# A change to a kernel

A Trainium2 kernel in raw Bass. Each change is traced through the code before it is run; then its result is given, and at the end why.

## The inputs

From the reference program:

~~~python
kernel_name = 'mk_adaln_ffn_d1_seqx_r8_1f7107'
~~~

The reference program's inputs, by name, type and shape:

~~~text
x: float32 [32, 32, 256]
itok_B_1_198: int32 [32]
L0_cond_weights: float32 [200, 32, 32]
L0_ffn_gate_w: float32 [256, 8]
L0_ffn_w1: float32 [8, 256, 1024]
L0_ffn_b1: float32 [8, 1024]
L0_ffn_w2: float32 [8, 1024, 256]
L0_ffn_b2: float32 [8, 256]
L0_ffn_wd: float32 [8, 256, 32]
L0_ffn_wu: float32 [8, 32, 256]
L0_ffn_sw1: float32 [256, 1024]
L0_ffn_sb1: float32 [1024]
L0_ffn_sw2: float32 [1024, 256]
L0_ffn_sb2: float32 [256]
L0_ffn_swd: float32 [256, 32]
L0_ffn_swu: float32 [32, 256]
~~~

## The kernel

This version passes the check below. Parts that the changes do not touch are left out, as marked.

~~~python
from contextlib import ExitStack
import concourse.bass as bass
from concourse import mybir
F32 = mybir.dt.float32
F32R = mybir.dt.float32r
BF16 = mybir.dt.bfloat16
I32 = mybir.dt.int32
U32 = mybir.dt.uint32
ALU = mybir.AluOpType
ACT = mybir.ActivationFunctionType
AX_X = mybir.AxisListType.X
P = 128
B, C, D = 32, 32, 256
T = B * C
NT = T // P
SPT = P // C
E, K = 8, 2
H = 4 * D
RANK = 32
CAP = int(T * 1.25 / E)
SLOTS = K * CAP
SHARED_SCALE = 0.2
KD = D // P
NF = H // P
HT = NF + 1
HALF = T // 2
HTILES = HALF // P
QUARTER = HALF // 2
QTILES = QUARTER // P
EARLY = HTILES + QTILES
LAST = E + 2
ROW = D + 4
VALUES = 3
ST = (SLOTS + P - 1) // P
ST_ROWS = [min(P, SLOTS - s * P) for s in range(ST)]
CHUNKS = 4
LATE_LO = 1
FC = H // CHUNKS
FT = NF // CHUNKS
FEW = 2 * P + P // 4
STEP = P // 8
COUNT_AT = 4
MAP_AT = 2
TOKENS_AFTER = (3, 4, 5, 6)
ROWS_FROM = E // 2
STEPS_AT = (2, 4)
SIZES = [FEW - STEP * sum(r >= s for s in STEPS_AT) for r in range(E)]
WARM_UP = 6
ON_DVE, ON_ACT, ON_POOL = ((1, 0), (1, 1), (0, 0)), ((0, 3), (0, 2), (1, 3)), ((0, 1), (1, 2))
OUT_OF_REACH = -1.0e30
PAST_END = float(1 << 20)
N_BIAS1, N_SBIAS1 = E * NF, NF
N_BIAS = N_BIAS1 + N_SBIAS1
LOW = 3 * RANK
LOW_GATE = LOW + 2 * E
def build(nc, x, itok, cond_w, gate_w, w1, b1, w2, b2, wd, wu, sw1, sb1, sw2, sb2, swd, swu, out, slot_rows, cond_rows):
    with ExitStack() as ctx:
        def sb(name, shape, dt=F32):
            return ctx.enter_context(nc.sbuf_tensor(name, shape, dt))
        def bank(name):
            return ctx.enter_context(nc.psum_tensor(name, [P, 512], F32))
        def sem(name):
            return ctx.enter_context(nc.semaphore(name))
        hid_ps = [bank(f"hid_ps{i}") for i in range(3)]
        y_ps = [bank(f"y_ps{i}") for i in range(2)]
        turn_ps = [bank(f"turn_ps{i}") for i in range(2)]
        row_ps = bank("row_ps")
        ident = sb("ident", [P, P])
        before = sb("before", [P, P], BF16)
# ... lines 70 to 108 left out
        at_place = sb("at_place", [P, NT, K, P], F32R)
# ... lines 110 to 113 left out
        slot_src = sb("slot_src", [P, E, ST], I32)
# ... lines 115 to 119 left out
        warm_act = sb("warm_act", [P, 1])
# ... lines 121 to 124 left out
        base = sb("base", [P, NT, D])
        xct_h = sb("xct_h", [P, KD, T], F32R)
        xct_l = sb("xct_l", [P, KD, T], F32R)
# ... lines 128 to 133 left out
        y_t = sb("y_t", [P, KD, SLOTS])
        y_flat = y_t[:, :, :].rearrange("p k n -> p (k n)")
        keyed = y_flat[:, 0:NT * K * E * ST].rearrange("p (t k e s) -> p t k e s", t=NT, k=K, e=E)
        y_row = sb("y_row", [P, ST, D])
        w1_raw = sb("w1_raw", [P, KD, H])
        wd_raw = sb("wd_raw", [P, KD, RANK])
# ... lines 140 to 145 left out
        w2_h = [sb(f"w2_h{i}", [P, NF, D], F32R) for i in range(2)]
        w2_l = [sb(f"w2_l{i}", [P, NF, D], F32R) for i in range(2)]
        wu_s = [sb(f"wu_s{i}", [P, D], F32R) for i in range(2)]
        gelu_f = sb("gelu_f", [P, 3, HALF])
        scores = token_row[0:2 * E, :, :].rearrange("p t f -> p (t f)")[:, 0:T]
        xct_f = base[:, :, :].rearrange("p t f -> p (t f)").rearrange("p (k n) -> p k n", k=KD)
        cond_t = gelu_f[0:C, :, :].rearrange("p r n -> p (r n)")[:, 0:C * B]
        hid_h = sb("hid_h", [P, NF, HALF], F32R)
        hid_l = sb("hid_l", [P, NF, HALF], F32R)
        low_s = sb("low_s", [P, HALF], F32R)
        itok_in = sem("itok_in")
        x_loaded = [sem(f"x_loaded{h}") for h in range(2)]
        gate_in = sem("gate_in")
        biases_in = sem("biases_in")
        w1_in = sem("w1_in")
        wd_in = sem("wd_in")
        w2_in = sem("w2_in")
# ... lines 163 to 165 left out
        slots_in = [sem(f"slots_in{i}") for i in range(2)]
# ... lines 167 to 169 left out
        combined = sem("combined")
# ... lines 171 to 186 left out
        low_ready = sem("low_ready")
# ... lines 188 to 206 left out
        map_made = sem("map_made")
        used_known = sem("used_known")
        w1_hi = sem("w1_hi")
        w1_lo = sem("w1_lo")
        wd_hi = sem("wd_hi")
        wd_lo = sem("wd_lo")
        w2_hi = sem("w2_hi")
        w2_lo = sem("w2_lo")
        wu_hi = sem("wu_hi")
        wu_lo = sem("wu_lo")
        hid_made = sem("hid_made")
        hid_gelu = sem("hid_gelu")
        hid_split = sem("hid_split")
        y_made = sem("y_made")
        base_done = sem("base_done")
        sums_back = sem("sums_back")
        y_copied = sem("y_copied")
        y_turned = sem("y_turned")
        y_weighted = sem("y_weighted")
        slots_turned = sem("slots_turned")
        slots_hi = sem("slots_hi")
        slots_lo = sem("slots_lo")
        side_math = sem("side_math")
        slots_sided = sem("slots_sided")
        x_v = x.rearrange("b c f -> (b c) f").rearrange("(t p) f -> p t f", p=P)
        out_v = out[0:T, :].rearrange("(t p) f -> p t f", p=P)
        spare_v = out[T:T + SLOTS, :].rearrange("(p j) f -> p j f", p=64)
        cond_v = cond_w.rearrange("s c d -> s (c d)")
        cond_dc = cond_g[:, :].rearrange("b (c d) -> b d c", c=C)
        diag_v = cond_t.rearrange("c (d t g) -> c g t d", d=C, g=SPT)
        sw1_v = sw1.rearrange("(k p) f -> p k f", p=P)
        swd_v = swd.rearrange("(k p) r -> p k r", p=P)
        sw2_v = sw2.rearrange("(t p) f -> p t f", p=P)
        x_rows = slot_rows.rearrange("a b -> (a b)")[0:T * D].rearrange("(t f) -> t f", f=D)
        x_rows_v = x_rows.rearrange("(t p) f -> p t f", p=P)
        w1_v = w1.rearrange("e (k p) f -> e p k f", p=P)
        w2_v = w2.rearrange("e (t p) f -> e p t f", p=P)
        wd_v = wd.rearrange("e (k p) r -> e p k r", p=P)
        def hid_count(u, j):
            return u * HT + (j + 1)
        def diag_part(half, g):
            d = slice(half * (C // 2), (half + 1) * (C // 2))
            return cond_diag[g * C:(g + 1) * C, :, g * C + d.start:g * C + d.stop], diag_v[:, g, :, d]
        def hid_before(v):
            return v * HT
        def wd_pair(v, par):
# ... lines 253 to 259 left out
        def hid_ring(u):
            return [hid_ps[2], y_ps[1], y_ps[0], hid_ps[0], hid_ps[1], turn_ps[1]] if u == 0 else hid_ps
        def hid_bank(u, j):
            return row_ps if u == 1 and j == 0 else hid_ring(u)[j % len(hid_ring(u))]
        token_bank = [hid_bank(0, j) for j in TOKENS_AFTER]
        rows_bank = [y_ps[0], y_ps[1], row_ps]
        rows_tiles = [ST - 1] + list(range(ST - 1))
        TURNED_AT = 2
        def y_before(v):
            return EARLY + sum(KD if e < ROWS_FROM else ST for e in range(v - 2))
        block = ctx.enter_context(nc.Block())
        @block.sync
        def _(sp):
            at_rank = {}
            def load_first(v):
                if v == 1:
                    sp.wait_ge(order_known, 1)
                if v <= E:
                    e = at_rank[v] = sp.value_load(order[0:1, v - 1:v], min_val=0, max_val=E - 1)
                sp.wait_ge(w1_lo, v * CHUNKS)
                sp.dma_start(w1_raw[:, :, :], w1_v[e] if v <= E else sw1_v).then_inc(w1_in, 16)
                sp.wait_ge(wd_lo, v)
                sp.dma_start(wd_raw[:, :, :], wd_v[e] if v <= E else swd_v).then_inc(wd_in, 16)
                sp.wait_ge(wu_lo, v)
                for g in range(3):
                    sp.dma_start(wu_raw[g * RANK:(g + 1) * RANK, :], wu[e] if v <= E else swu).then_inc(wu_in, 16)
                sp.dma_start(wu_raw[LOW:LOW + 2, :],
                             (b2[e] if v <= E else sb2).partition_broadcast(2)).then_inc(wu_in, 16)
            def load_second(v):
                sp.wait_ge(w2_lo, v * CHUNKS)
                sp.dma_start(w2_raw[:, :, :], w2_v[at_rank[v]] if v <= E else sw2_v).then_inc(w2_in, 16)
            sp.dma_start(itok_col[:, :], itok.rearrange("(b a) -> b a", a=1)).then_inc(itok_in, 16)
            sp.dma_start(x_in[:, 0:HTILES, :], x_v[:, 0:HTILES, :]).then_inc(x_loaded[0], 16)
            sp.dma_start(gate_raw[:, :, :], gate_w.rearrange("(k p) e -> p k e", p=P)).then_inc(gate_in, 16)
            sp.dma_start(wd_raw[:, :, :], swd_v).then_inc(wd_in, 16)
            sp.wait_ge(cond_in, 16)
            sp.dma_start(x_in[:, HTILES:NT, :], x_v[:, HTILES:NT, :]).then_inc(x_loaded[1], 16)
            sp.dma_start(w1_raw[:, :, 0:H // 2], sw1_v[:, :, 0:H // 2]).then_inc(w1_in, 16)
            sp.dma_start(w1_raw[:, :, H // 2:H], sw1_v[:, :, H // 2:H]).then_inc(w1b_in, 16)
            sp.dma_start(w2_raw[:, :, :], sw2_v).then_inc(w2_in, 16)
            for g in range(3):
                sp.dma_start(wu_raw[g * RANK:(g + 1) * RANK, :], swu).then_inc(wu_in, 16)
            sp.wait_ge(rows_zero, 1)
            sp.dma_start(wu_raw[LOW:LOW + 2, :], sb2.partition_broadcast(2)).then_inc(wu_in, 16)
            for h in range(2):
                sp.wait_ge(rows_copied, (h + 1) * NT // 4)
                half = slice(h * HTILES, (h + 1) * HTILES)
                sp.dma_start(x_rows_v[:, half, :], token_row[:, half, :]).then_inc(x_rows_out[h], 16)
            load_first(1)
            load_second(1)
            sp.wait_ge(empty_made, 1)
            sp.dma_start(spare_v, empty_row[0:64, :].unsqueeze(1).to_broadcast([64, SLOTS // 64, D])).then_inc(spare_out, 16)
            sp.wait_ge(x_loaded[1], 16)
            sp.dma_start(out_v[:, EARLY:NT, :], x_in[:, EARLY:NT, :]).then_inc(base_out, 16)
            sp.wait_ge(base_done, HTILES)
            sp.dma_start(out_v[:, 0:HTILES, :], base[:, 0:HTILES, :]).then_inc(base_out, 16)
            load_first(2)
            load_second(2)
            sp.wait_ge(base_done, EARLY)
            sp.dma_start(out_v[:, HTILES:EARLY, :], base[:, HTILES:EARLY, :]).then_inc(base_out, 16)
            for v in range(3, E + 2):
                load_first(v)
                load_second(v)
            sp.wait_ge(spare_out, 16)
            sp.wait_ge(combined, 16 * ST * E)
            sp.dma_start(base[:, EARLY:NT, :], out_v[:, EARLY:NT, :]).then_inc(sums_back, 16)
            for t in range(EARLY, NT):
                sp.wait_ge(base_done, t + 1)
                sp.dma_start(out_v[:, t:t + 1, :], base[:, t:t + 1, :]).then_inc(base_out, 16)
            sp.wait_ge(base_out, 16 * (3 + QTILES))
        @block.gpsimd
        def _(pool):
# ... lines 332 to 341 left out
            pool.iota(rank_of[:, :, :], pattern=[[0, NT], [-1, E]], base=E, channel_multiplier=0,
                      allow_small_or_imprecise_dtypes=True).then_inc(consts, 1)
            pool.wait_ge(consts, 2)
            pool.affine_select(out=before[:, :], in_=ones[:, :], compare_op=ALU.is_gt, fill=0.0, base=0,
# ... lines 346 to 356 left out
            pool.iota(row_of[:, :, :], pattern=[[1, E], [0, E]], base=0, channel_multiplier=0,
                      allow_small_or_imprecise_dtypes=True).then_inc(consts, 1)
            pool.iota(col_of[:, :, :], pattern=[[0, E], [1, E]], base=0, channel_multiplier=0,
                      allow_small_or_imprecise_dtypes=True).then_inc(consts, 1)
            def wd_hi_part(v, par):
                if v >= 2:
                    pool.wait_ge(hid_made, hid_before(v))
                pool.wait_ge(wd_in, 16 * (v + 1))
                pool.tensor_copy(wd_pair(v, par)[0], wd_raw[:, :, :].unsqueeze(2).to_broadcast(
                    [P, KD, 3, RANK])).then_inc(wd_hi, 1)
            def wu_hi_part(v, par):
                if v >= 2:
                    pool.wait_ge(y_made, y_before(v))
                pool.wait_ge(wu_in, 64 * (v + 1))
                pool.tensor_copy(wu_s[par][:, :], wu_raw[:, :]).then_inc(wu_hi, 1)
            def gather(e, par):
                if e >= 2:
                    pool.wait_ge(slots_turned, (e - 1) * KD)
                for s in range(ST):
                    n = ST_ROWS[s]
                    pool.indirect_dma_start(
                        out=slot_in[par][0:n, s, :], out_offset=None, in_=x_rows,
                        in_offset=bass.IndirectOffsetOnAxis(ap=slot_src[0:n, e, s:s + 1].bitcast(U32),
                                                            axis=0)).then_inc(slots_in[par], 16)
            def combine(e, par):
                pool.wait_ge(y_weighted, e * ST + 1)
                if e > 0:
                    pool.wait_ge(combined, e * (16 * ST))
                for i, s in enumerate(rows_tiles if e >= ROWS_FROM else range(ST)):
                    n = ST_ROWS[s]
                    if i > 0:
                        pool.wait_ge(y_weighted, e * ST + i + 1)
                    pool.indirect_dma_start(
                        out=out, out_offset=bass.IndirectOffsetOnAxis(ap=slot_tok[0:n, e, s:s + 1].bitcast(U32), axis=0),
                        in_=y_row[0:n, s, :], in_offset=None,
                        compute_op=ALU.add).then_inc(combined, 16)
            wd_hi_part(0, 0)
            pool.wait_ge(wd_hi, 1)
# ... lines 395 to 429 left out
                for i, s in enumerate(STEPS_AT):
                    ins = pool.tensor_scalar(steps_down[:, i, :], rank_at[:, :], float(s), float(STEP), ALU.is_ge, ALU.mult)
                ins.then_inc(rank_ready, 1)
            rank_experts()
            wd_hi_part(1, 1)
            wu_hi_part(1, 1)
            pool.wait_ge(slots_sided, 1)
            for h in range(2):
                pool.wait_ge(x_rows_out[h], 16)
            gather(0, 0)
            pool.wait_ge(slots_in[0], 16 * ST)
            gather(1, 1)
            def period(e, par):
                if e + 2 < E:
                    gather(e + 2, par)
                wd_hi_part(e + 2, par)
                wu_hi_part(e + 2, par)
                if e == 1:
                    pool.wait_ge(base_out, 48)
                    pool.wait_ge(spare_out, 16)
                if e > 0:
                    combine(e - 1, 1 - par)
# ... lines 452 to 455 left out
        def _(act):
# ... lines 457 to 459 left out
            def w1_chunk(v, par, c):
                if c == 0:
                    act.wait_ge(w1_in, 16 * (v + 1))
                act.activation(w1_h[par][:, :, c * FC:(c + 1) * FC], w1_raw[:, :, c * FC:(c + 1) * FC],
                               ACT.Copy).then_inc(w1_hi, 1)
            def w2_chunk(v, par, c):
                if c == 0:
                    act.wait_ge(w2_in, 16 * (v + 1))
                    if v >= 2:
                        act.wait_ge(y_made, y_before(v))
                act.activation(w2_h[par][:, c * FT:(c + 1) * FT, :], w2_raw[:, c * FT:(c + 1) * FT, :],
                               ACT.Copy).then_inc(w2_hi, 1)
# ... lines 472 to 486 left out
            def copy_rows(b):
                act.wait_ge(rows_made, b + 1)
                act.activation(token_row[:, 2 * b:2 * b + 2, :],
                               token_bank[b][:, :].rearrange("p (t f) -> p t f", t=2), ACT.Copy).then_inc(rows_copied, 1)
# ... lines 491 to 500 left out
            def gelu_tile(u, j, n, bias):
                act.wait_ge(hid_made, made_count(u, j))
                if u == 1 and j == 0:
                    act.wait_ge(y_made, HTILES)
                if u == 0 and j < 3:
                    pass
                else:
                    act.wait_ge(hid_split, hid_count(u, j) - 3)
                src = hid_bank(u, j)
                if j == 0:
                    act.activation(gelu_f[2 * RANK:3 * RANK, 0, 0:n], src[2 * RANK:3 * RANK, 0:n], ACT.Gelu)
                    act.activation(low_s[0:LOW, 0:n], src[0:LOW, 0:n], ACT.Gelu).then_inc(hid_gelu, 1)
                else:
                    act.activation(gelu_f[:, j % 3, 0:n], src[:, 0:n], ACT.Gelu, bias=bias(j - 1))
                    act.activation(hid_h[:, j - 1, 0:n], src[:, 0:n], ACT.Gelu, bias=bias(j - 1)).then_inc(hid_gelu, 1)
            def slots_hi_part():
                for k in range(KD):
                    act.activation(xs_h[:, k, :], turn_ps[k][:, 0:SLOTS], ACT.Copy).then_inc(slots_hi, 1)
            shared_bias = lambda f: bias_t[:, N_BIAS1 + f:N_BIAS1 + f + 1]
            for j in range(HT):
# ... lines 521 to 528 left out
                    act.activation(used_raw[:, :, :], turn_ps[0][:, NT * K * E:(NT + 1) * K * E].rearrange(
                        "p (k e) -> p k e", k=K), ACT.Copy).then_inc(used_copied, 1)
            for b in range(NT // 2):
                copy_rows(b)
            act.wait_ge(centred, 1)
            act.activation(expd[:, :, :], expd[:, :, :], ACT.Exp).then_inc(expd_made, 1)
            for j in range(HT):
                gelu_tile(1, j, QUARTER, shared_bias)
            for c in range(CHUNKS):
                w1_chunk(1, 1, c)
            for c in range(CHUNKS):
                w2_chunk(1, 1, c)
                if c == 0:
                    act.wait_ge(slots_turned, KD)
                    slots_hi_part()
            act.wait_ge(bias_sorted, 1)
            def period(e, par):
                for j in range(HT):
                    gelu_tile(e + 2, j, SLOTS, lambda f: bias_s[:, e, f:f + 1])
                for c in range(CHUNKS):
                    w1_chunk(e + 2, par, c)
                    if c == 1 and e < E - 1:
                        act.wait_ge(slots_turned, e * KD + 2 * KD)
                        slots_hi_part()
                for c in range(CHUNKS):
                    w2_chunk(e + 2, par, c)
                for m in range(KD if e < ROWS_FROM else 0):
                    act.wait_ge(y_made, y_before(e + 2) + (m + 1))
                    act.activation(y_t[:, m, :], y_ps[m][:, 0:SLOTS], ACT.Copy).then_inc(y_copied, 1)
            for e in range(E):
                period(e, e % 2)
            for j in range(HT):
                gelu_tile(LAST, j, QUARTER, shared_bias)
        @block.vector
        def _(dve):
            dve.memset(warm_act[:, :], 0.0).then_inc(warm_set, 1)
            dve.memset(wu_raw[LOW:P, :], 0.0).then_inc(rows_zero, 1)
            dve.memset(cond_diag[:, :, :], 0.0).then_inc(diag_zero, 1)
            dve.memset(less_high[:, :], 0.0)
            dve.memset(low_s[LOW:P, :].bitcast(F32), 0.0).then_inc(low_ready, 1)
            dve.wait_ge(low_ready, 1)
            dve.memset(less_high[RANK:2 * RANK, :], -1.0)
            dve.memset(less_high[LOW:LOW + 1, :], -1.0)
            dve.memset(low_s[LOW:LOW + 2, :].bitcast(F32), 1.0).then_inc(low_ready, 1)
            def w1_chunk(c, par, v):
                dve.wait_ge(w1_hi, v * CHUNKS + c + 1)
                cols = slice(c * FC, (c + 1) * FC)
                dve.tensor_tensor(w1_l[par][:, :, cols], w1_raw[:, :, cols], w1_h[par][:, :, cols].bitcast(F32),
                                  ALU.subtract).then_inc(w1_lo, 1)
            def w2_chunk(c, par, v):
                dve.wait_ge(w2_hi, v * CHUNKS + c + 1)
                rows = slice(c * FT, (c + 1) * FT)
                dve.tensor_tensor(w2_l[par][:, rows, :], w2_raw[:, rows, :], w2_h[par][:, rows, :].bitcast(F32),
                                  ALU.subtract).then_inc(w2_lo, 1)
            def wd_part(par, v):
                dve.wait_ge(wd_hi, v + 1)
                hi, lo = wd_pair(v, par)
                dve.tensor_tensor(lo, wd_raw[:, :, :].unsqueeze(2).to_broadcast([P, KD, 3, RANK]), hi.bitcast(F32),
                                  ALU.subtract).then_inc(wd_lo, 1)
            def wu_part(par, v):
                dve.wait_ge(wu_hi, v + 1)
                dve.wait_ge(low_ready, 2)
                dve.scalar_tensor_tensor(out=wu_s[par][:, :], in0=wu_s[par][:, :].bitcast(F32), scalar=less_high[:, 0:1],
                                         in1=wu_raw[:, :], op0=ALU.mult, op1=ALU.add).then_inc(wu_lo, 1)
            def split_tile(u, j, n):
                dve.wait_ge(hid_gelu, hid_count(u, j))
                if j == 0:
                    lo = slice(2 * RANK, 3 * RANK)
                    dve.tensor_tensor(low_s[lo, 0:n], gelu_f[lo, 0, 0:n], low_s[lo, 0:n].bitcast(F32),
                                      ALU.subtract).then_inc(hid_split, 1)
                else:
                    dve.tensor_tensor(hid_l[:, j - 1, 0:n], gelu_f[:, j % 3, 0:n], hid_h[:, j - 1, 0:n].bitcast(F32),
                                      ALU.subtract).then_inc(hid_split, 1)
# ... lines 602 to 621 left out
            def copy_scores(h):
                dve.wait_ge(hid_made, made_count(h, 0))
                dve.tensor_copy(scores[:, h * HALF:(h + 1) * HALF], hid_bank(h, 0)[LOW:LOW_GATE, :]).then_inc(scores_copied, 1)
# ... lines 625 to 632 left out
            def step(ins):
                steps[0] += 1
                ins.then_inc(route, 1)
                dve.wait_ge(route, steps[0])
            def over_e(ap):
                return ap.unsqueeze(2).to_broadcast([P, NT, E])
# ... lines 639 to 653 left out
            def centre():
                dve.tensor_tensor(expd[:, :, 0:E], logits[:, :, :], over_e(top[0][:, :]), ALU.subtract)
                dve.tensor_tensor(expd[:, :, E], top[1][:, :], top[0][:, :], ALU.subtract).then_inc(centred, 1)
# ... lines 657 to 699 left out
            def value_tokens():
# ... lines 701 to 704 left out
                                      values[:, :, k, :].unsqueeze(3).to_broadcast([P, NT, VALUES, E * ST]),
                                      ALU.mult).then_inc(keyed_made, 1)
                step(dve.tensor_tensor(used_by[:, :], used[:, 0, :], used[:, 1, :], ALU.add))
                for i in range(len(STEPS_AT)):
                    step(dve.tensor_tensor(used_by[:, :], used_by[:, :], steps_down[:, i, :], ALU.add))
                dve.tensor_reduce(most_used[:, :], used_by[:, :], AX_X, ALU.max).then_inc(used_known, 1)
            def sort_biases():
                picks = y_t[:, :, :].rearrange("p k n -> p (k n)")[:, 0:E * NF * E].rearrange("p (r f e) -> p r f e", r=E, f=NF)
                dve.tensor_tensor(picks, bias_t[:, 0:N_BIAS1].rearrange("p (e f) -> p f e", e=E).unsqueeze(1).to_broadcast(
                    [P, E, NF, E]), has_rank[:, :, :].unsqueeze(2).to_broadcast([P, E, NF, E]), ALU.mult).then_inc(bias_picked, 1)
                dve.wait_ge(bias_picked, 1)
                dve.tensor_reduce(bias_s[:, :, :], picks, AX_X, ALU.add).then_inc(bias_sorted, 1)
            def side_data():
                dve.wait_ge(map_made, 1)
                turned = turn_ps[1][:, 0:VALUES * E * ST].rearrange("p (v e s) -> p v e s", v=VALUES, e=E)
                token = turned[:, 0, :, :]
                dve.tensor_scalar(slot_src[:, :, :], token, -1.0, 0.0, ALU.add, ALU.max)
                dve.tensor_scalar(slot_free[:, :, :], token, 0.0, None, ALU.is_equal).then_inc(side_math, 1)
                dve.tensor_copy(slot_w[:, :, :], turned[:, 1, :, :]).then_inc(side_math, 1)
                dve.wait_ge(side_math, 2)
                dve.tensor_tensor(slot_row[:, :, :], slot_free[:, :, :], spare_row[:, :, :], ALU.mult).then_inc(side_math, 1)
                dve.tensor_tensor(slot_w[:, :, :], slot_w[:, :, :], turned[:, 2, :, :], ALU.add)
                dve.wait_ge(side_math, 3)
                dve.scalar_tensor_tensor(out=slot_tok[:, :, :], in0=token, scalar=-1.0, in1=slot_row[:, :, :],
                                         op0=ALU.add, op1=ALU.add).then_inc(slots_sided, 1)
            def shared_row(t):
                dve.wait_ge(y_made, t + 1)
                dve.scalar_tensor_tensor(out=base[:, t, :], in0=y_ps[t % 2][:, 0:D], scalar=SHARED_SCALE,
                                         in1=x_in[:, t, :], op0=ALU.mult, op1=ALU.add).then_inc(base_done, 1)
            def slots_lo_part(e):
                for k in range(KD):
                    dve.wait_ge(slots_hi, e * KD + (k + 1))
                    dve.tensor_tensor(xs_l[:, k, :], turn_ps[k][:, 0:SLOTS], xs_h[:, k, :].bitcast(F32),
                                      ALU.subtract).then_inc(slots_lo, 1)
            def weigh_rows(e, par):
                if e > 0:
                    dve.wait_ge(combined, e * (16 * ST))
                dve.wait_ge(slots_sided, 1)
                for s in range(ST):
                    n = ST_ROWS[s]
                    dve.wait_ge(y_turned, e * ST + (1 if s == 0 else ST))
                    src = y_ps[0][0:n, 0:D] if s == 0 else row_ps[0:n, (s - 1) * D:s * D]
                    dve.tensor_scalar(y_row[0:n, s, :], src, slot_w[0:n, e, s:s + 1], None,
                                      ALU.mult).then_inc(y_weighted, 1)
            def weigh_made(e):
                dve.wait_ge(combined, e * (16 * ST))
                dve.wait_ge(slots_sided, 1)
                for i, s in enumerate(rows_tiles):
                    n = ST_ROWS[s]
                    dve.wait_ge(y_made, y_before(e + 2) + (i + 1))
                    dve.tensor_scalar(y_row[0:n, s, :], rows_bank[s][0:n, 0:D], slot_w[0:n, e, s:s + 1], None,
                                      ALU.mult).then_inc(y_weighted, 1)
            choose(0)
            choose(1)
# ... lines 759 to 785 left out
                split_tile(1, j, QUARTER)
                if j == MAP_AT:
                    side_data()
                if j == MAP_AT + 2:
                    wd_part(1, 1)
                    wu_part(1, 1)
            for c in range(CHUNKS):
                w1_chunk(c, 1, 1)
            w2_chunk(0, 1, 1)
            shared_row(HTILES)
            slots_lo_part(0)
            sort_biases()
            shared_row(HTILES + 1)
            w2_chunk(1, 1, 1)
            w2_chunk(2, 1, 1)
            w2_chunk(3, 1, 1)
            def period(e, par, rows=True):
                for j in range(HT):
                    split_tile(e + 2, j, SLOTS)
                    if rows and j == 3:
                        if e - 1 < ROWS_FROM:
                            weigh_rows(e - 1, 1 - par)
                        else:
                            weigh_made(e - 1)
                    if rows and 2 <= j < LATE_LO + 2:
                        w2_chunk(CHUNKS - LATE_LO - 2 + j, 1 - par, e + 1)
                for c in range(CHUNKS):
                    w1_chunk(c, par, e + 2)
                    if c == 1:
                        wd_part(par, e + 2)
                        wu_part(par, e + 2)
                        if e < E - 1:
                            slots_lo_part(e + 1)
                for c in range(CHUNKS - LATE_LO):
                    w2_chunk(c, par, e + 2)
            period(0, 0, rows=False)
            for e in range(1, E):
                period(e, e % 2)
            def last_row(t):
                dve.wait_ge(y_made, y_before(LAST) + (t - EARLY + 1))
                dve.wait_ge(sums_back, 16)
                dve.scalar_tensor_tensor(out=base[:, t, :], in0=y_ps[t % 2][:, 0:D], scalar=SHARED_SCALE,
                                         in1=base[:, t, :], op0=ALU.mult, op1=ALU.add).then_inc(base_done, 1)
            weigh_made(E - 1)
            for j in range(HT):
                split_tile(LAST, j, QUARTER)
                if j == 2:
                    w2_chunk(CHUNKS - 1, 1, E + 1)
            for t in range(EARLY, NT):
                last_row(t)
        @block.tensor
        def _(pe):
            def three(out_ap, l_h, l_l, r_h, r_l, start, stop):
                pe.matmul(out_ap, l_h, r_h, start=start, stop=False)
                pe.matmul(out_ap, l_h, r_l, start=False, stop=False)
                return pe.matmul(out_ap, l_l, r_h, start=False, stop=stop)
# ... lines 842 to 846 left out
            pe.wait_ge(biases_in, 32)
            pe.transpose(row_ps[:, 0:N_BIAS], bias_rows[0:N_BIAS, :], ident[0:N_BIAS, 0:N_BIAS]).then_inc(bias_turned, 1)
            for h in range(2):
                pe.wait_ge(diag_dve, len(ON_DVE))
# ... lines 851 to 885 left out
            def hidden(u, j, par, v, x_h, x_l, cols, n):
                if j > 0 and (j - 1) % FT == 0:
                    pe.wait_ge(w1_lo, v * CHUNKS + ((j - 1) // FT + 1))
                if j == 0:
                    pe.wait_ge(wd_lo, v + 1)
                if u < 2 and j == 0:
                    pe.wait_ge(gate_lo, 1)
                    pe.wait_ge(xct_lo, (u + 1) * KD)
                elif u > 0 or j >= len(hid_ring(0)):
                    pe.wait_ge(hid_gelu, hid_count(u, j) - len(hid_ring(u)))
                m = P if j > 0 else LOW if u > 1 else LOW_GATE
                dst = hid_bank(u, j)[0:m, 0:n]
                for k in range(KD):
                    if j == 0 and u < 2:
                        l_h, l_l = low_gate_h[:, k, :], low_gate_l[:, k, :]
                    elif j == 0:
                        l_h, l_l = (w[:, k, :, :].rearrange("p g r -> p (g r)") for w in (wd_h[par], wd_l[par]))
                    else:
                        l_h, l_l = (w[:, k, (j - 1) * P:j * P] for w in (w1_h[par], w1_l[par]))
                    ins = three(dst, l_h, l_l, x_h[:, k, cols], x_l[:, k, cols], k == 0, k == KD - 1)
                ins.then_inc(hid_made, 1)
            def shared_out(h, t):
                n = h * HTILES + t
                if t == 0:
                    pe.wait_ge(wu_lo, 1)
                    pe.wait_ge(hid_split, h * HT + 1)
                if n >= 2:
                    pe.wait_ge(base_done, n - 1)
                elif n == 0:
                    pe.wait_ge(hid_gelu, hid_count(0, HT - 1))
                dst = y_ps[n % 2][:, 0:D]
                cols = slice(t * P, (t + 1) * P)
                pe.matmul(dst, low_s[:, cols], wu_s[0][:, :], start=True, stop=False)
                for f in range(NF):
                    if n == 0 and f % FT == 0:
                        pe.wait_ge(w2_lo, f // FT + 1)
                    if t == 0:
                        pe.wait_ge(hid_split, h * HT + (f + 2))
                    ins = three(dst, hid_h[:, f, cols], hid_l[:, f, cols], w2_h[0][:, f, :], w2_l[0][:, f, :],
                                False, f == NF - 1)
                ins.then_inc(y_made, 1)
            def expert_out(e, m, par, size):
                v = e + 1
                if m == 0:
                    pe.wait_ge(w2_lo, v * CHUNKS + CHUNKS)
                    pe.wait_ge(wu_lo, v + 1)
                    if e == 0:
                        pe.wait_ge(base_done, EARLY)
                    else:
                        pe.wait_ge(y_weighted, e * ST)
                dst = y_ps[m][:, 0:size]
                cols = slice(m * P, (m + 1) * P)
                pe.wait_ge(hid_split, hid_count(e + 2, 0))
                pe.matmul(dst, wu_s[par][:, cols], low_s[:, 0:size], start=True, stop=False)
                for f in range(NF):
                    if m == 0:
                        pe.wait_ge(hid_split, hid_count(e + 2, f + 1))
                    ins = three(dst, w2_h[par][:, f, cols], w2_l[par][:, f, cols], hid_h[:, f, 0:size],
                                hid_l[:, f, 0:size], False, f == NF - 1)
                ins.then_inc(y_made, 1)
            def rows_out(e, par, size):
                v = e + 1
                pe.wait_ge(w2_lo, v * CHUNKS + CHUNKS)
                pe.wait_ge(wu_lo, v + 1)
                pe.wait_ge(y_weighted, e * ST)
                pe.wait_ge(hid_split, hid_count(e + 2, 0))
                tiles = [s for s in rows_tiles if size > s * P]
                if ST - 1 not in tiles:
                    pe.matmul(rows_bank[ST - 1][0:ST_ROWS[ST - 1], 0:D], low_s[:, (ST - 1) * P:SLOTS], wu_s[par][:, :],
                              start=True, stop=True).then_inc(y_made, 1)
                for s in tiles:
                    n = min(P, size - s * P)
                    dst = rows_bank[s][0:n, 0:D]
                    cols = slice(s * P, s * P + n)
                    pe.matmul(dst, low_s[:, cols], wu_s[par][:, :], start=True, stop=False)
                    for f in range(NF):
                        if s == tiles[0]:
                            pe.wait_ge(hid_split, hid_count(e + 2, f + 1))
                        ins = three(dst, hid_h[:, f, cols], hid_l[:, f, cols], w2_h[par][:, f, :], w2_l[par][:, f, :],
                                    False, f == NF - 1)
                    ins.then_inc(y_made, 1)
            def turn_slots(e, par, tiles):
                pe.wait_ge(slots_in[par], (e // 2 + 1) * 16 * ST)
                if e == 0:
                    pe.wait_ge(consts, 11)
                    pe.wait_ge(slots_sided, 1)
                else:
                    pe.wait_ge(slots_lo, e * KD)
                for k in range(KD):
                    for s in range(tiles):
                        ins = pe.transpose(turn_ps[k][:, s * P:(s + 1) * P], slot_in[par][:, s, k * P:(k + 1) * P],
                                           ident[:, :])
                    ins.then_inc(slots_turned, 1)
            def turn_results(e):
                pe.wait_ge(y_copied, e * KD + 1)
                if e > 0:
                    pe.wait_ge(y_weighted, e * ST)
                for m in range(KD):
                    if m > 0:
# ... lines 985 to 1020 left out
                    for b in range(NT // 2):
                        make_rows(b)
                for t in range(HTILES if h == 0 else QTILES):
                    shared_out(h, t)
                    if h == 1 and t == 0:
                        turn_slots(0, 0, ST)
            def experts(sizes):
                for e, size in enumerate(sizes):
                    other = (e + 1) % 2
                    pe.wait_ge(slots_lo, (e + 1) * KD)
                    for j in range(HT):
                        hidden(e + 2, j, other, e + 1, xs_h, xs_l, slice(0, size), size)
                        if 0 < e <= ROWS_FROM and j == TURNED_AT:
                            turn_results(e - 1)
                    if e < E - 1:
                        turn_slots(e + 1, other, (sizes[e + 1] + P - 1) // P)
                    if e < ROWS_FROM:
                        for m in range(KD):
                            expert_out(e, m, other, size)
                    else:
                        rows_out(e, other, size)
            pe.wait_ge(used_known, 1)
            most = pe.value_load(most_used[0:1, 0:1], min_val=0, max_val=SLOTS)
            with pe.If(most <= FEW):
                experts(SIZES)
            with pe.Else():
                experts([SLOTS] * E)
            for j in range(HT):
                hidden(LAST, j, 1, E + 1, xct_h, xct_l, slice(HALF + QUARTER, T), QUARTER)
            pe.wait_ge(w2_lo, (E + 2) * CHUNKS)
            pe.wait_ge(wu_lo, E + 2)
            pe.wait_ge(y_weighted, E * ST)
            pe.wait_ge(hid_split, hid_count(LAST, 0))
            for t in range(QTILES):
                dst = y_ps[(EARLY + t) % 2][:, 0:D]
                cols = slice(t * P, (t + 1) * P)
                pe.matmul(dst, low_s[:, cols], wu_s[1][:, :], start=True, stop=False)
                for f in range(NF):
                    if t == 0:
                        pe.wait_ge(hid_split, hid_count(LAST, f + 1))
                    ins = three(dst, hid_h[:, f, cols], hid_l[:, f, cols], w2_h[1][:, f, :], w2_l[1][:, f, :],
                                False, f == NF - 1)
                ins.then_inc(y_made, 1)
_INS = ["x", "itok_B_1_198", "L0_cond_weights", "L0_ffn_gate_w", "L0_ffn_w1", "L0_ffn_b1", "L0_ffn_w2", "L0_ffn_b2",
        "L0_ffn_wd", "L0_ffn_wu", "L0_ffn_sw1", "L0_ffn_sb1", "L0_ffn_sw2", "L0_ffn_sb2", "L0_ffn_swd", "L0_ffn_swu"]
def kernel(**inputs):
    import numpy as np
    import concourse.bacc as bacc
    from concourse.bass_utils import run_bass_kernel_spmd
    nc = bacc.Bacc("TRN2", target_bir_lowering=False, num_devices=1)
    arrays, args = {}, []
    for name in _INS:
        a = np.ascontiguousarray(inputs[name])
        arrays[f"in_{name}"] = a
        args.append(nc.dram_tensor(f"in_{name}", a.shape, mybir.dt.from_np(a.dtype), kind="ExternalInput").ap())
    out = nc.dram_tensor("out_rows", (T + SLOTS, D), F32, kind="ExternalOutput").ap()
    slot_rows = nc.dram_tensor("slot_rows", (E * SLOTS, ROW), F32, kind="Internal").ap()
    cond_rows = nc.dram_tensor("cond_rows", (B, C * C), F32, kind="Internal").ap()
    build(nc, *args, out, slot_rows, cond_rows)
    r = run_bass_kernel_spmd(nc, [arrays], core_ids=[0])
    return r.results[0]["out_rows"][0:T].reshape(B, C, D)
~~~

## The check

Each version is built for the chip and then run in the instruction-level simulator with its race detector on. The run must end, and the outputs must be finite and agree with the reference within bounds. A version can fail by a data race, a semaphore race, a deadlock, NaN or inf, wrong values, a read of memory that it has not written, or a refusal by the build. The simulator fills memory that was never written with NaN and refuses most reads of bytes that still belong to an earlier tile.

## Change 1, to the kernel above

~~~diff
--- before.py
+++ after.py
@@ -33,6 +33,9 @@
 VALUES = 3
 ST = (SLOTS + P - 1) // P
 ST_ROWS = [min(P, SLOTS - s * P) for s in range(ST)]
+LEAST = K * T // E
+TILES = [ST] * (E - 1) + [LEAST // P]
+SCATTERS = sum(TILES)
 CHUNKS = 4
 LATE_LO = 1
 FC = H // CHUNKS
@@ -46,7 +49,7 @@
 STEPS_AT = (2, 4)
 SIZES = [FEW - STEP * sum(r >= s for s in STEPS_AT) for r in range(E)]
 WARM_UP = 6
-ON_DVE, ON_ACT, ON_POOL = ((1, 0), (1, 1), (0, 0)), ((0, 3), (0, 2), (1, 3)), ((0, 1), (1, 2))
+ON_DVE, ON_ACT, ON_POOL = ((1, 0), (1, 1)), ((0, 3), (0, 2), (1, 3)), ((0, 1), (0, 0), (1, 2))
 OUT_OF_REACH = -1.0e30
 PAST_END = float(1 << 20)
 N_BIAS1, N_SBIAS1 = E * NF, NF
@@ -153,6 +156,7 @@
         hid_h = sb("hid_h", [P, NF, HALF], F32R)
         hid_l = sb("hid_l", [P, NF, HALF], F32R)
         low_s = sb("low_s", [P, HALF], F32R)
+        low_last = at_place[:, 0, :, :].rearrange("p k c -> p (k c)")
         itok_in = sem("itok_in")
         x_loaded = [sem(f"x_loaded{h}") for h in range(2)]
         gate_in = sem("gate_in")
@@ -217,6 +221,8 @@
         hid_made = sem("hid_made")
         hid_gelu = sem("hid_gelu")
         hid_split = sem("hid_split")
+        low_last_gelu = sem("low_last_gelu")
+        low_last_made = sem("low_last_made")
         y_made = sem("y_made")
         base_done = sem("base_done")
         sums_back = sem("sums_back")
@@ -227,6 +233,7 @@
         slots_hi = sem("slots_hi")
         slots_lo = sem("slots_lo")
         side_math = sem("side_math")
+        sources_known = sem("sources_known")
         slots_sided = sem("slots_sided")
         x_v = x.rearrange("b c f -> (b c) f").rearrange("(t p) f -> p t f", p=P)
         out_v = out[0:T, :].rearrange("(t p) f -> p t f", p=P)
@@ -243,7 +250,7 @@
         w2_v = w2.rearrange("e (t p) f -> e p t f", p=P)
         wd_v = wd.rearrange("e (k p) r -> e p k r", p=P)
         def hid_count(u, j):
-            return u * HT + (j + 1)
+            return u * HT + (j + 1) - (1 if u == LAST else 0)
         def diag_part(half, g):
             d = slice(half * (C // 2), (half + 1) * (C // 2))
             return cond_diag[g * C:(g + 1) * C, :, g * C + d.start:g * C + d.stop], diag_v[:, g, :, d]
@@ -263,10 +270,11 @@
             return row_ps if u == 1 and j == 0 else hid_ring(u)[j % len(hid_ring(u))]
         token_bank = [hid_bank(0, j) for j in TOKENS_AFTER]
         rows_bank = [y_ps[0], y_ps[1], row_ps]
-        rows_tiles = [ST - 1] + list(range(ST - 1))
+        def rows_tiles(e):
+            return [ST - 1] * (TILES[e] == ST) + list(range(ST - 1))
         TURNED_AT = 2
         def y_before(v):
-            return EARLY + sum(KD if e < ROWS_FROM else ST for e in range(v - 2))
+            return EARLY + sum(KD if e < ROWS_FROM else TILES[e] for e in range(v - 2))
         block = ctx.enter_context(nc.Block())
         @block.sync
         def _(sp):
@@ -276,15 +284,16 @@
                     sp.wait_ge(order_known, 1)
                 if v <= E:
                     e = at_rank[v] = sp.value_load(order[0:1, v - 1:v], min_val=0, max_val=E - 1)
-                sp.wait_ge(w1_lo, v * CHUNKS)
-                sp.dma_start(w1_raw[:, :, :], w1_v[e] if v <= E else sw1_v).then_inc(w1_in, 16)
-                sp.wait_ge(wd_lo, v)
-                sp.dma_start(wd_raw[:, :, :], wd_v[e] if v <= E else swd_v).then_inc(wd_in, 16)
+                if v <= E:
+                    sp.wait_ge(wd_lo, v)
+                    sp.dma_start(wd_raw[:, :, :], wd_v[e]).then_inc(wd_in, 16)
                 sp.wait_ge(wu_lo, v)
                 for g in range(3):
                     sp.dma_start(wu_raw[g * RANK:(g + 1) * RANK, :], wu[e] if v <= E else swu).then_inc(wu_in, 16)
                 sp.dma_start(wu_raw[LOW:LOW + 2, :],
                              (b2[e] if v <= E else sb2).partition_broadcast(2)).then_inc(wu_in, 16)
+                sp.wait_ge(w1_lo, v * CHUNKS)
+                sp.dma_start(w1_raw[:, :, :], w1_v[e] if v <= E else sw1_v).then_inc(w1_in, 16)
             def load_second(v):
                 sp.wait_ge(w2_lo, v * CHUNKS)
                 sp.dma_start(w2_raw[:, :, :], w2_v[at_rank[v]] if v <= E else sw2_v).then_inc(w2_in, 16)
@@ -321,7 +330,7 @@
                 load_first(v)
                 load_second(v)
             sp.wait_ge(spare_out, 16)
-            sp.wait_ge(combined, 16 * ST * E)
+            sp.wait_ge(combined, 16 * SCATTERS)
             sp.dma_start(base[:, EARLY:NT, :], out_v[:, EARLY:NT, :]).then_inc(sums_back, 16)
             for t in range(EARLY, NT):
                 sp.wait_ge(base_done, t + 1)
@@ -372,7 +381,7 @@
             def gather(e, par):
                 if e >= 2:
                     pool.wait_ge(slots_turned, (e - 1) * KD)
-                for s in range(ST):
+                for s in range(TILES[e]):
                     n = ST_ROWS[s]
                     pool.indirect_dma_start(
                         out=slot_in[par][0:n, s, :], out_offset=None, in_=x_rows,
@@ -382,7 +391,7 @@
                 pool.wait_ge(y_weighted, e * ST + 1)
                 if e > 0:
                     pool.wait_ge(combined, e * (16 * ST))
-                for i, s in enumerate(rows_tiles if e >= ROWS_FROM else range(ST)):
+                for i, s in enumerate(rows_tiles(e) if e >= ROWS_FROM else range(ST)):
                     n = ST_ROWS[s]
                     if i > 0:
                         pool.wait_ge(y_weighted, e * ST + i + 1)
@@ -433,7 +442,7 @@
             rank_experts()
             wd_hi_part(1, 1)
             wu_hi_part(1, 1)
-            pool.wait_ge(slots_sided, 1)
+            pool.wait_ge(sources_known, 1)
             for h in range(2):
                 pool.wait_ge(x_rows_out[h], 16)
             gather(0, 0)
@@ -442,7 +451,8 @@
             def period(e, par):
                 if e + 2 < E:
                     gather(e + 2, par)
-                wd_hi_part(e + 2, par)
+                if e + 2 <= E:
+                    wd_hi_part(e + 2, par)
                 wu_hi_part(e + 2, par)
                 if e == 1:
                     pool.wait_ge(base_out, 48)
@@ -532,6 +542,7 @@
                 copy_rows(b)
             act.wait_ge(centred, 1)
             act.activation(expd[:, :, :], expd[:, :, :], ACT.Exp).then_inc(expd_made, 1)
+            act.activation(warm_act[:, :], warm_act[:, :], ACT.Gelu)
             for j in range(HT):
                 gelu_tile(1, j, QUARTER, shared_bias)
             for c in range(CHUNKS):
@@ -541,6 +552,10 @@
                 if c == 0:
                     act.wait_ge(slots_turned, KD)
                     slots_hi_part()
+            last_cols = slice(QUARTER, 2 * QUARTER)
+            act.wait_ge(map_made, 1)
+            act.activation(gelu_f[2 * RANK:3 * RANK, 0, last_cols], row_ps[2 * RANK:LOW, last_cols], ACT.Gelu)
+            act.activation(low_last[0:LOW, :], row_ps[0:LOW, last_cols], ACT.Gelu).then_inc(low_last_gelu, 1)
             act.wait_ge(bias_sorted, 1)
             def period(e, par):
                 for j in range(HT):
@@ -557,7 +572,7 @@
                     act.activation(y_t[:, m, :], y_ps[m][:, 0:SLOTS], ACT.Copy).then_inc(y_copied, 1)
             for e in range(E):
                 period(e, e % 2)
-            for j in range(HT):
+            for j in range(1, HT):
                 gelu_tile(LAST, j, QUARTER, shared_bias)
         @block.vector
         def _(dve):
@@ -708,17 +723,18 @@
                 for i in range(len(STEPS_AT)):
                     step(dve.tensor_tensor(used_by[:, :], used_by[:, :], steps_down[:, i, :], ALU.add))
                 dve.tensor_reduce(most_used[:, :], used_by[:, :], AX_X, ALU.max).then_inc(used_known, 1)
-            def sort_biases():
-                picks = y_t[:, :, :].rearrange("p k n -> p (k n)")[:, 0:E * NF * E].rearrange("p (r f e) -> p r f e", r=E, f=NF)
+            picks = y_flat[:, 0:E * NF * E].rearrange("p (r f e) -> p r f e", r=E, f=NF)
+            def pick_biases():
                 dve.tensor_tensor(picks, bias_t[:, 0:N_BIAS1].rearrange("p (e f) -> p f e", e=E).unsqueeze(1).to_broadcast(
                     [P, E, NF, E]), has_rank[:, :, :].unsqueeze(2).to_broadcast([P, E, NF, E]), ALU.mult).then_inc(bias_picked, 1)
+            def sort_biases():
                 dve.wait_ge(bias_picked, 1)
                 dve.tensor_reduce(bias_s[:, :, :], picks, AX_X, ALU.add).then_inc(bias_sorted, 1)
             def side_data():
                 dve.wait_ge(map_made, 1)
                 turned = turn_ps[1][:, 0:VALUES * E * ST].rearrange("p (v e s) -> p v e s", v=VALUES, e=E)
                 token = turned[:, 0, :, :]
-                dve.tensor_scalar(slot_src[:, :, :], token, -1.0, 0.0, ALU.add, ALU.max)
+                dve.tensor_scalar(slot_src[:, :, :], token, -1.0, 0.0, ALU.add, ALU.max).then_inc(sources_known, 1)
                 dve.tensor_scalar(slot_free[:, :, :], token, 0.0, None, ALU.is_equal).then_inc(side_math, 1)
                 dve.tensor_copy(slot_w[:, :, :], turned[:, 1, :, :]).then_inc(side_math, 1)
                 dve.wait_ge(side_math, 2)
@@ -749,7 +765,7 @@
             def weigh_made(e):
                 dve.wait_ge(combined, e * (16 * ST))
                 dve.wait_ge(slots_sided, 1)
-                for i, s in enumerate(rows_tiles):
+                for i, s in enumerate(rows_tiles(e)):
                     n = ST_ROWS[s]
                     dve.wait_ge(y_made, y_before(e + 2) + (i + 1))
                     dve.tensor_scalar(y_row[0:n, s, :], rows_bank[s][0:n, 0:D], slot_w[0:n, e, s:s + 1], None,
@@ -789,16 +805,28 @@
                 if j == MAP_AT + 2:
                     wd_part(1, 1)
                     wu_part(1, 1)
+                if j == MAP_AT + 3:
+                    pick_biases()
+                if j == MAP_AT + 5:
+                    sort_biases()
             for c in range(CHUNKS):
                 w1_chunk(c, 1, 1)
             w2_chunk(0, 1, 1)
             shared_row(HTILES)
             slots_lo_part(0)
-            sort_biases()
             shared_row(HTILES + 1)
             w2_chunk(1, 1, 1)
             w2_chunk(2, 1, 1)
             w2_chunk(3, 1, 1)
+            def low_of_last():
+                dve.wait_ge(low_last_gelu, 1)
+                lo = slice(2 * RANK, LOW)
+                dve.tensor_tensor(low_last[lo, :], gelu_f[lo, 0, QUARTER:2 * QUARTER], low_last[lo, :].bitcast(F32),
+                                  ALU.subtract).then_inc(low_last_made, 1)
+                dve.memset(low_last[LOW:P, :].bitcast(F32), 0.0).then_inc(low_ready, 1)
+                dve.wait_ge(low_ready, 3)
+                dve.memset(low_last[LOW:LOW + 2, :].bitcast(F32), 1.0).then_inc(low_last_made, 1)
+            low_of_last()
             def period(e, par, rows=True):
                 for j in range(HT):
                     split_tile(e + 2, j, SLOTS)
@@ -812,7 +840,8 @@
                 for c in range(CHUNKS):
                     w1_chunk(c, par, e + 2)
                     if c == 1:
-                        wd_part(par, e + 2)
+                        if e + 2 <= E:
+                            wd_part(par, e + 2)
                         wu_part(par, e + 2)
                         if e < E - 1:
                             slots_lo_part(e + 1)
@@ -827,7 +856,7 @@
                 dve.scalar_tensor_tensor(out=base[:, t, :], in0=y_ps[t % 2][:, 0:D], scalar=SHARED_SCALE,
                                          in1=base[:, t, :], op0=ALU.mult, op1=ALU.add).then_inc(base_done, 1)
             weigh_made(E - 1)
-            for j in range(HT):
+            for j in range(1, HT):
                 split_tile(LAST, j, QUARTER)
                 if j == 2:
                     w2_chunk(CHUNKS - 1, 1, E + 1)
@@ -949,8 +978,8 @@
                 pe.wait_ge(wu_lo, v + 1)
                 pe.wait_ge(y_weighted, e * ST)
                 pe.wait_ge(hid_split, hid_count(e + 2, 0))
-                tiles = [s for s in rows_tiles if size > s * P]
-                if ST - 1 not in tiles:
+                tiles = [s for s in rows_tiles(e) if size > s * P]
+                if TILES[e] == ST and ST - 1 not in tiles:
                     pe.matmul(rows_bank[ST - 1][0:ST_ROWS[ST - 1], 0:D], low_s[:, (ST - 1) * P:SLOTS], wu_s[par][:, :],
                               start=True, stop=True).then_inc(y_made, 1)
                 for s in tiles:
@@ -965,7 +994,7 @@
                                     False, f == NF - 1)
                     ins.then_inc(y_made, 1)
             def turn_slots(e, par, tiles):
-                pe.wait_ge(slots_in[par], (e // 2 + 1) * 16 * ST)
+                pe.wait_ge(slots_in[par], 16 * sum(TILES[par:e + 1:2]))
                 if e == 0:
                     pe.wait_ge(consts, 11)
                     pe.wait_ge(slots_sided, 1)
@@ -1024,6 +1053,23 @@
                     shared_out(h, t)
                     if h == 1 and t == 0:
                         turn_slots(0, 0, ST)
+            def last_quarter():
+                for j in range(1, HT):
+                    hidden(LAST, j, 1, E + 1, xct_h, xct_l, slice(HALF + QUARTER, T), QUARTER)
+                pe.wait_ge(w2_lo, (E + 2) * CHUNKS)
+                pe.wait_ge(wu_lo, E + 2)
+                pe.wait_ge(y_weighted, SCATTERS)
+                pe.wait_ge(low_last_made, 2)
+                for t in range(QTILES):
+                    dst = y_ps[(EARLY + t) % 2][:, 0:D]
+                    cols = slice(t * P, (t + 1) * P)
+                    pe.matmul(dst, low_last[:, cols], wu_s[1][:, :], start=True, stop=False)
+                    for f in range(NF):
+                        if t == 0:
+                            pe.wait_ge(hid_split, hid_count(LAST, f + 1))
+                        ins = three(dst, hid_h[:, f, cols], hid_l[:, f, cols], w2_h[1][:, f, :], w2_l[1][:, f, :],
+                                    False, f == NF - 1)
+                    ins.then_inc(y_made, 1)
             def experts(sizes):
                 for e, size in enumerate(sizes):
                     other = (e + 1) % 2
@@ -1039,28 +1085,13 @@
                             expert_out(e, m, other, size)
                     else:
                         rows_out(e, other, size)
+                last_quarter()
             pe.wait_ge(used_known, 1)
             most = pe.value_load(most_used[0:1, 0:1], min_val=0, max_val=SLOTS)
             with pe.If(most <= FEW):
                 experts(SIZES)
             with pe.Else():
-                experts([SLOTS] * E)
-            for j in range(HT):
-                hidden(LAST, j, 1, E + 1, xct_h, xct_l, slice(HALF + QUARTER, T), QUARTER)
-            pe.wait_ge(w2_lo, (E + 2) * CHUNKS)
-            pe.wait_ge(wu_lo, E + 2)
-            pe.wait_ge(y_weighted, E * ST)
-            pe.wait_ge(hid_split, hid_count(LAST, 0))
-            for t in range(QTILES):
-                dst = y_ps[(EARLY + t) % 2][:, 0:D]
-                cols = slice(t * P, (t + 1) * P)
-                pe.matmul(dst, low_s[:, cols], wu_s[1][:, :], start=True, stop=False)
-                for f in range(NF):
-                    if t == 0:
-                        pe.wait_ge(hid_split, hid_count(LAST, f + 1))
-                    ins = three(dst, hid_h[:, f, cols], hid_l[:, f, cols], w2_h[1][:, f, :], w2_l[1][:, f, :],
-                                False, f == NF - 1)
-                ins.then_inc(y_made, 1)
+                experts([SLOTS] * (E - 1) + [LEAST])
 _INS = ["x", "itok_B_1_198", "L0_cond_weights", "L0_ffn_gate_w", "L0_ffn_w1", "L0_ffn_b1", "L0_ffn_w2", "L0_ffn_b2",
         "L0_ffn_wd", "L0_ffn_wu", "L0_ffn_sw1", "L0_ffn_sb1", "L0_ffn_sw2", "L0_ffn_sb2", "L0_ffn_swd", "L0_ffn_swu"]
 def kernel(**inputs):
~~~

### Trace

1. The hunks, in order.
- Constants: `LEAST` = 2*1024//8 = 256, `TILES` = seven 3s and a 2, `SCATTERS` = 23. ON_DVE drops to two parts and ON_POOL rises to three.
- `low_last` is a new view of `at_place[:, 0]`, [128, 256] F32R.
- Semaphores `low_last_gelu`, `low_last_made` and `sources_known` are new. `hid_count` loses 1 at u = LAST = 10.
- `rows_tiles(e)`, `y_before` and the gather, combine, turn and weigh counts follow `TILES`.
- SP: `load_first` is reordered, with no wd load for v = 9. Pool and DVE skip wd for v = 9.
- ACT: a `warm_act` Gelu is added; after the w2 chunks of v = 1 come two Gelus of `row_ps` into `gelu_f[64:96, 0, 256:512]` and `low_last`. The LAST loop starts at j = 1.
- DVE: `pick_biases` and `sort_biases` move into the u = 1 split loop; `low_of_last` is new.
- PE: `last_quarter` runs inside both branches, without j = 0.

2. Counts for rank 7. Its rows tiles are [0, 1]; `rows_out` with size 256 gives `tiles` = [0, 1] and no filler matmul, so two `y_made` increments. `weigh_made(7)` makes two increments, and `y_weighted` ends at 21 + 2 = 23 = `SCATTERS`. `combine(7)` waits for 22, then 23, and issues two scatters; SP waits for 16*23. `turn_slots(7)` waits for 16*sum(TILES[1:8:2]) = 16*11, and the gathers give 3+3+3+2 = 11. SIZES[7] = 288 - 32 = 256 in one branch and `LEAST` in the other. The counts agree.

3. Is 256 slots enough for rank 7? The experts are ranked by use, and the mean of 2048 assignments over eight is 256. The least used cannot exceed the mean, provided the ranking descends; `rank_experts` is partly left out. This closes as far as the lines go.

4. Semaphore numbers of LAST. HT = 9. `hid_count(9, 8)` = 90; `hid_count(10, 1)` = 90 + 2 - 1 = 91, so the skipped tile is accounted for. `hidden(10, 1)` uses `hid_ps[1]` and waits `hid_gelu` ≥ 88, while the earlier user of that bank, (9, 7), is count 89. Is that a hole? In `rows_out(7)` PE has already waited `hid_split` ≥ `hid_count(9, 8)` = 90, which follows every Gelu up to 90. The hole is closed by that line. For j = 4 the wait is 94 - 3 = 91, the count of (10, 1), the right one. ACT's slot-1 write of `gelu_f` at (10, 1) follows through `hid_made` from that same PE order.

5. What is in `row_ps[0:96, 256:512]`? `hid_bank(1, 0)` is `row_ps`, and `copy_scores(1)` reads all 512 columns of it for tokens 512 to 1023, so columns 256 to 511 are the last quarter. Who overwrites it? `turn_results(0)` is PE work at e = 1, j = 2, after `y_copied` ≥ 1, which ACT gives in period 0 after the new Gelus. The token banks at j = 3 to 6 are hid_ps[0], hid_ps[1], turn_ps[1] and hid_ps[2]. The body of `map_slots` is left out. On the printed lines the contents survive.

6. `low_last` lies over `at_place[:, 0]`. ACT waits `map_made` before writing, so PE's map has been made. Rows 0:96 come from ACT, DVE subtracts rows 64:96, then memsets 96:128 to 0 and, after `low_ready` ≥ 3, rows 96:98 to 1. PE waits `low_last_made` ≥ 2, and one producer makes both increments. All 128 contracted rows are written before the matmul. Starts 64 and 96 are ordinary quadrant starts.

7. `pick_biases` writes `y_flat`, which `keyed` shares. It runs at j = 5 of the split loop, after `side_data` at j = 2 waited `map_made`. `y_t` is next written by ACT in period 0 after `bias_sorted`. Closed.

8. The wd skip: `hidden(LAST, 0)` is gone, so nothing waits for a tenth `wd_lo`. Pool, DVE and SP all stop at v = 8. In the reordered `load_first` the wd, wu and w1 DMAs each keep their own wait, and all three feeders on DVE come from earlier v. No cycle appears.

9. Now the scratch `gelu_f[64:96, 0, 256:512]`. ACT writes it, then increments `low_last_gelu` with the second Gelu. DVE reads it in `low_of_last`: `gelu_f[lo, 0, QUARTER:2 * QUARTER]`. Who writes those bytes next? ACT's `period(0)` begins with `gelu_tile(2, 0, SLOTS, ...)`, whose first activation writes `gelu_f[2 * RANK:3 * RANK, 0, 0:n]` with n = SLOTS = 2*160 = 320. Columns 256 to 319 of the same rows and slot overlap, 64 columns of what DVE must read.

10. Does any wait hold that write back until DVE has read? Between the new Gelus and the write ACT waits:
- `bias_sorted` ≥ 1: DVE gives it at j = 7 of the u = 1 split loop, before `low_of_last`. In the old place it came before too, but there was no such reader then.
- `hid_split` ≥ `hid_count(2, 0)` - 3 = 19 - 3 = 16: met by `split_tile(1, 6)`.
- `hid_made` for (2, 0): PE.

11. Can PE carry the order? `hidden(2, 0)` waits `slots_lo` ≥ 2, `wd_lo` ≥ 2 and `hid_gelu` ≥ 16. DVE's `slots_lo_part(0)` stands before `shared_row(HTILES + 1)`, three `w2_chunk` calls and then `low_of_last`. PE's wait on `used_known` is from routing, and its waits on `base_done` in `shared_out` reach at most 4. The `low_last_made` wait comes only in `last_quarter`. `made_count` is partly left out, but it counts PE's `hid_made`, and no printed PE wait before `hidden(2, 0)` follows `low_of_last`.

12. So the DVE read and the ACT write of columns 256:320 have no path between them. They may also meet in time: ACT has only waits already met after `low_last_gelu`, while DVE may still be in `w2_chunk(3, 1, 1)`. The Trainium skill's overview states that engines run in parallel and synchronize only through semaphores, so ACT's queue order does not bind DVE's read.

13. Smaller places. Pool's `sources_known` follows the write of `slot_src`, and both `side_math` counts are unchanged. The moved diagonal part (0, 0) lies in left-out loops. `warm_act` is set by DVE under `warm_set`, whose wait is left out.

14. Weighing: the counts, banks and new operand writers close. The remaining fault is the unordered pair on `gelu_f[64:96, 0, 256:320]`, present on every schedule as a missing edge. The forecast is that the race detector reports a data race between DVE's `low_of_last` and ACT's Gelu of tile (2, 0).

Verdict before the run: it fails with a data race (chance of passing: 8 in 100).

### Result

The version failed with a data race.

~~~text
RaceCondition: Single-core race (core 0)
WRITE(gelu_f) without proper synchronization with prior op READ(gelu_f) which is DVE instruction #120, but this WRITE is only synchronized with DVE instructions through #115.
Prior Instruction I-1468 : DVE TensorTensor wait:S[low_last_gelu]>=1 out=[dt.float32r@at_place_set+131072:[[2048, 32], [1, 256]]] in=[dt.float32@gelu_f_set+98560:[[1536, 32], [1, 256]], dt.float32@at_place_set+131072:[[2048, 32], [1, 256]]] op=AluOpType.subtract  update:S[low_last_made]++1
Current Instruction I-799 : ACT Activation wait:S[hid_split]>=16 out=[dt.float32@gelu_f_set+98304:[[1536, 32], [1, 320]]] in=[dt.float32@hid_ps0_set+32768:[[512, 32], [1, 320]], 0, 1, 0] func=ActivationFunctionType.Gelu 
~~~

## Trying a fix

Steps 9 to 12 found this pair. I-1468 is the subtract in `low_of_last`, DVE #120; I-799 is ACT's first Gelu of tile (2, 0), 320 columns wide, synchronized with DVE only through #115. ACT needs the subtract's `low_last_made` increment before `period(0)`.

~~~diff
--- before.py
+++ after.py
@@ -558,4 +558,5 @@
             act.activation(low_last[0:LOW, :], row_ps[0:LOW, last_cols], ACT.Gelu).then_inc(low_last_gelu, 1)
             act.wait_ge(bias_sorted, 1)
+            act.wait_ge(low_last_made, 1)
             def period(e, par):
                 for j in range(HT):
~~~

The subtract makes the first `low_last_made` increment, so ACT cannot overwrite its scratch earlier. The second increment follows on DVE and harms neither wait. No cycle appears: `low_of_last` and the DVE work before it need only ACT work already issued and PE work before `experts`. The counts of rank 7 and LAST close on recount. The remaining risk is a hidden fault in left-out lines, such as the moved diagonal part or `made_count`. Chance of passing: 85 in 100.

The patched version passed the check.

The pass confirms that ACT's wait on `low_last_made` supplies the missing order; the patched version was not run on a chip. It cures the fault. The first Gelu of tile (2, 0) now waits for the subtract and the DVE work before it, so that overlap is given up. The forecast's "need only ACT work already issued and PE work" is false: `wd_part(1, 1)` also waits for Pool's `wd_hi`, and `turn_slots(0, 0, ST)` for Pool's gathers.

## Why change 1 failed

Before the change, `hid_split` ≥ 16 sufficed for tile (2, 0), since the last reader of `gelu_f` slot 0 was `split_tile(1, 6)`. The change added a later reader that this count does not cover.

The rule, from the message and the Trainium skill's overview: engines order only through semaphores, so a rewrite needs a path from the last reader. A chip has the same missing edge and could subtract overwritten values; not run there.

The trace in hindsight. Steps 9 to 12 decided it and name the very pair in the message.

Step 12 overstates: "ACT has only waits already met after `low_last_gelu`". Tile (2, 0) also waits `hid_made`, which PE gives only after `hidden(2, 0)`; nothing printed shows that met by then. The missing order stands without it.

The counts recheck: 23 scatters, 11 gathers, 88 against 89 and 90, 16, 64 columns. Steps 3, 5, 6, 11 and 13 lean partly on left-out lines. The patched version's pass leaves no checker failure in the places closed in steps 2 to 8, for these inputs and the branch that ran; it settles nothing about a chip.

To carry over. When a change borrows part of a rotating scratch buffer for an extra producer and reader, find the next write of those bytes and check that a wait on it, or one before it in its engine's queue, follows the new reader, since the old count may cover only the old readers.
